# A change to a kernel

A Trainium2 kernel in raw Bass for eight cores. Each change is traced through the code before it is run; then its result is given, and at the end why.

## The inputs

From the reference program:

~~~python
kernel_name = 'mk_dlrm_tower_d1_rec_r8_6d6032'
~~~

The reference program's inputs, by name, type and shape, before any split over the cores:

~~~text
dense_ctx: float32 [1024, 16]
ids: int32 [1024, 39]
tbl_0: float32 [12500, 16]
tbl_1: float32 [12500, 16]
tbl_2: float32 [125000, 16]
tbl_3: float32 [125000, 16]
tbl_4: float32 [12500, 16]
tbl_5: float32 [1000, 16]
tbl_6: float32 [12500, 16]
tbl_7: float32 [1000, 16]
tbl_8: float32 [125000, 16]
tbl_9: float32 [1000, 16]
tbl_10: float32 [125000, 16]
tbl_11: float32 [12500, 16]
tbl_12: float32 [12500, 16]
tbl_13: float32 [12500, 16]
tbl_14: float32 [125000, 16]
tbl_15: float32 [1250, 16]
tbl_16: float32 [125000, 16]
tbl_17: float32 [1000, 16]
tbl_18: float32 [1250, 16]
tbl_19: float32 [12500, 16]
tbl_20: float32 [125000, 16]
tbl_21: float32 [1250, 16]
tbl_22: float32 [1250, 16]
tbl_23: float32 [125000, 16]
tbl_24: float32 [125000, 16]
tbl_25: float32 [125000, 16]
tbl_26: float32 [1250, 16]
tbl_27: float32 [125000, 16]
tbl_28: float32 [1000, 16]
tbl_29: float32 [1250, 16]
tbl_30: float32 [1250, 16]
tbl_31: float32 [12500, 16]
tbl_32: float32 [125000, 16]
tbl_33: float32 [1250, 16]
tbl_34: float32 [1250, 16]
tbl_35: float32 [12500, 16]
tbl_36: float32 [1250, 16]
tbl_37: float32 [125000, 16]
tbl_38: float32 [1000, 16]
W_top1: float32 [272, 512]
b_top1: float32 [512]
W_top2: float32 [512, 256]
b_top2: float32 [256]
W_top3: float32 [256, 1]
L0_rec_W0: float32 [128, 1521, 1]
L0_rec_W1: float32 [128, 4992, 1]
~~~

## The kernel

This version passes the check below.

~~~python
from contextlib import ExitStack
import numpy as np
import concourse.bass as bass
from concourse import mybir
F32 = mybir.dt.float32
F32R = mybir.dt.float32r
BF16 = mybir.dt.bfloat16
I32 = mybir.dt.int32
U16 = mybir.dt.uint16
ALU = mybir.AluOpType
ACT = mybir.ActivationFunctionType
AX = mybir.AxisListType
CORES = 8
P = 128
SETS = 5
BIG = 25
PHASES = (3, 3, 3, 3, 3, 1)
GROUP = 8
OFFSETS = ((0, 3, 11, 29, 0), (0, 2, 9, 14, 1), (0, 2, 6, 22, 15))
PRODUCTS = ((0, 1), (0, 2), (0, 3), (1, 2), (1, 3), (2, 3), (0, 4))
ARRS = len(OFFSETS[0])
KEPT = 3
BLOCKS = len(OFFSETS)
NPROD = len(PRODUCTS)
PROD_RING = 8
BIG_LOW, SMALL_HIGH, SMALL_LOW = 32, 64, 96
LOW_ROWS = P
W1_PIECES = 4
WARM = (6, 6, 6)
SPACE = 160
def pairs_of(nf):
    seen, out = set(), [[None] * BLOCKS for _ in PRODUCTS]
    for t in range(BLOCKS):
        for n, (i, j) in enumerate(PRODUCTS):
            dist = (OFFSETS[t][j] - OFFSETS[t][i]) % nf
            dist = min(dist, nf - dist)
            if dist not in seen:
                seen.add(dist)
                out[n][t] = [((f + OFFSETS[t][i]) % nf, (f + OFFSETS[t][j]) % nf) for f in range(nf)]
    assert seen == set(range(nf // 2 + 1))
    return out
def phase_plan():
    plan, b0, j0 = [], 0, 0
    for groups in PHASES:
        nb = groups * GROUP
        j1 = -(-(b0 + nb) // SETS)
        plan.append((b0, nb, j0, j1 - j0))
        b0, j0 = b0 + nb, j1
    return plan, j0
def small_banks(highs):
    out, f, col = [], 0, 0
    while f < len(highs):
        n = 1
        while n < 3 and f + n < len(highs) and highs[f + n] == highs[f]:
            n += 1
        out.append((f, n, highs[f], col))
        f, col = f + n, col + n * highs[f] * 16
    return out, col
def build(nc, misc_in, idf_in, table, small_in, sels_in, w0_in, w1_in, wt_in, wdense_in, out, highs, NF, D, M1, M2, ND):
    H = P
    KR = BLOCKS * NF
    KG = SETS * BIG
    SMALL = NF - BIG
    NHI = max(highs)
    K1, K2 = M1 // P, M2 // P
    BANKS = 3
    plan, GATHERS = phase_plan()
    NPH = len(PHASES)
    NB = sum(PHASES) * GROUP
    COLS = max(PHASES) * GROUP * D
    GMAX = max(PHASES)
    XF = NF + 1
    HALF_B = GROUP // 2
    HALF_N = HALF_B * XF
    pairs = pairs_of(NF)
    rows = [NF * sum(x is not None for x in blocks) for blocks in pairs]
    banks, SCOLS = small_banks(highs)
    NSB = len(banks)
    HALF_COL = banks[2][3]
    BC = 4
    NBC = -(-SMALL // BC)
    DQ = D // 4
    assert all(x is not None for b, r in zip(pairs, rows) for x in b[:r // NF])
    assert K1 == BANKS + 1 and K2 == 2 and GROUP * D == P and NB == P and COLS <= 448 and GMAX * P <= 512 and GMAX * HALF_N <= 512
    assert NSB == 5 and NBC == 4 and BIG <= 32 and SMALL <= 32 and KG <= P and D == 16
    W_T1, W_T2 = 2 * M1, K1 * M2
    with ExitStack() as ctx:
        def sb(name, shape, dt=F32):
            return ctx.enter_context(nc.sbuf_tensor(name, shape, dt))
        def bank(name):
            return ctx.enter_context(nc.psum_tensor(name, [P, 512], F32))
        def sem(name):
            return ctx.enter_context(nc.semaphore(name))
        misc = sb("misc", [P, GATHERS + 1 + SMALL + 1 + SMALL + HALF_B], I32)
        at = [0]
        def part(n):
            at[0] += n
            return misc[:, at[0] - n:at[0]]
        idx_raw, first_row, ids_b = part(GATHERS), part(1), part(SMALL)
        row_no, number, mask = part(1).bitcast(F32), part(SMALL).bitcast(F32), part(HALF_B).bitcast(F32)
        ids_f = sb("ids_f", [SMALL, NB], I32)
        idx = sb("idx", [P, GATHERS], I32)
        lo_i = sb("lo_i", [SMALL, NB], I32)
        lo_bf = sb("lo_bf", [SMALL, NB], BF16)
        ident_bf = sb("ident_bf", [SMALL, SMALL], BF16)
        hi_i = sb("hi_i", [P, SMALL], I32)
        hi_f = sb("hi_f", [P, SMALL])
        hi_mask = sb("hi_mask", [P, SMALL, NHI])
        onehot = sb("onehot", [P, SMALL, NB])
        small = sb("small", [P, SCOLS])
        masked = [sb(f"masked{k}", [P, n, D, nh]) for k, (f, n, nh, c) in enumerate(banks)]
        es = sb("es", [P, D, 32])
        es_parts = sb("es_parts", [P, 1 + D, 64], F32R)
        xg = sb("xg", [KG, GATHERS, D])
        xg_high = sb("xg_high", [KG, GATHERS, D], F32R)
        xg_low = sb("xg_low", [KG, GATHERS, D], F32R)
        PICKS = SETS * 96
        sels_raw = sb("sels_raw", [P, P + PICKS + ARRS * KR], U16)
        sels = sb("sels", [P, P + PICKS + ARRS * KR], F32R)
        ident = sels[:, 0:P]
        pick_set = sels[0:KG, P:P + PICKS].rearrange("k (s f) -> k s f", f=96)
        sel = sels[:, P + PICKS:P + PICKS + ARRS * KR].rearrange("k (i r) -> k i r", r=KR)
        w0_raw = sb("w0_raw", [KR, 2, NPROD * H])
        w0 = sb("w0", [KR, NPROD * H])
        w1 = sb("w1", [P, NF, H])
        wt = sb("wt", [P, W_T1 + W_T2 + K2 + K2])
        wt1 = wt[:, 0:W_T1].rearrange("p (k n) -> p k n", k=2)
        wt2 = wt[:, W_T1:W_T1 + W_T2].rearrange("p (k n) -> p k n", k=K1)
        wt3 = wt[:, W_T1 + W_T2:W_T1 + W_T2 + K2]
        bt2 = wt[:, W_T1 + W_T2 + K2:W_T1 + W_T2 + 2 * K2]
        dense = sb("dense", [ND + 1, M1 + NB])
        wdense = dense[:, 0:M1]
        dense_t = dense[:, M1:M1 + NB]
        x_parts = sb("x_parts", [P, NB * D], F32R)
        arr = [[sb(f"arr{i}_{p}", [KR, COLS]) for i in range(KEPT)] for p in range(2)]
        prod = sb("prod", [KR, PROD_RING, COLS])
        h1_t = sb("h1_t", [P, GMAX, H])
        xd = [sb(f"xd{p}", [P, GMAX, HALF_B, XF]) for p in range(2)]
        g_sb = sb("g_sb", [H, XF, NB])
        z2 = sb("z2", [H, NB])
        m1 = sb("m1", [P, K1, NB])
        m2 = sb("m2", [P, K2, NB])
        y = sb("y", [1, NB])
        warm = sb("warm", [P, 512], BF16)
        spacer = sb("spacer", [P, GATHERS, SPACE])
        b_x = bank("b_x")
        b_arr = [bank(f"b_arr{i}") for i in range(BANKS)]
        b_l1 = [bank(f"b_l1_{i}") for i in range(2)]
        b_g = [bank(f"b_g{s}") for s in range(2)]
        x_t_out = b_x[:, 0:GMAX * XF].rearrange("p (g f) -> p g f", f=XF)
        b_bc = b_l1 + b_g
        b_small = b_arr + [b_x, b_l1[0]]
        b_str = [b_l1[1], b_g[0], b_g[1], b_arr[0]]
        b_z, b_m1, b_m2, b_y = b_l1[NPH % 2], b_arr + [b_x], b_g, b_l1[(NPH - 1) % 2]
        s_warm = sem("warm_ready")
        s_ids = sem("ids_loaded")
        s_idf = sem("small_ids_loaded")
        s_idx = sem("idx_ready")
        s_small_in = [sem(f"small_tables_loaded{i}") for i in range(2)]
        s_sel_in = sem("selections_loaded")
        s_w0 = sem("w0_loaded")
        s_w1 = sem("w1_loaded")
        s_wt = sem("mlp_weights_loaded")
        s_gather = [sem(f"gathered{p}") for p in range(NPH)]
        s_es0 = sem("es_cleared")
        s_idbf = sem("bf16_identity_ready")
        s_lo = sem("low_ids_ready")
        s_hi = sem("high_mask_ready")
        s_bc = sem("low_ids_spread")
        s_oh = sem("onehot_ready")
        s_rows = sem("small_rows_looked_up")
        s_masked = sem("small_rows_masked")
        s_es = sem("small_fields_ready")
        s_str = sem("small_fields_transposed")
        s_eshi = sem("small_fields_high_ready")
        s_eslo = sem("small_fields_low_ready")
        s_sxa = sem("small_x_copied_by_scalar")
        s_sxv = sem("small_x_copied_by_vector")
        s_idn = sem("identity_and_pick_ready")
        s_sel = sem("selections_ready")
        s_w0r = sem("w0_ready")
        s_ones = sem("xd_ones_ready")
        s_ghi = sem("gathered_high_ready")
        s_glo = sem("gathered_low_ready")
        s_pk = sem("x_picked")
        s_x = sem("x_ready")
        s_arr = sem("arrangement_made")
        s_kept = sem("arrangement_kept")
        s_prod = sem("product_ready")
        s_l1 = sem("product_used")
        s_htc = sem("h1_t_ready")
        s_xt = sem("x_transposed")
        s_xd = sem("xd_ready")
        s_g = sem("g_done")
        s_gc = sem("g_ready")
        s_gc_last = sem("last_g_half_ready")
        s_l2 = sem("layer2_done")
        s_z2 = sem("z2_ready")
        s_m1 = sem("mlp1_done")
        s_m1c = sem("m1_ready")
        s_m2 = sem("mlp2_done")
        s_m2c = sem("m2_second_half_ready")
        s_m2v = sem("m2_first_half_ready")
        s_m3 = sem("mlp3_done")
        s_y = sem("y_ready")
        s_out = sem("out_stored")
        block = ctx.enter_context(nc.Block())
        def cols_of(p):
            return plan[p][1] * D
        def x_cols(p):
            return slice(plan[p][0] * D, plan[p][0] * D + cols_of(p))
        def picked(p):
            c0 = plan[p][0] % SETS * D
            return slice(c0, c0 + cols_of(p))
        def g_out(p, s):
            b0, nb, G = plan[p][0], plan[p][1], PHASES[p]
            dst = g_sb[:, :, b0:b0 + nb].rearrange("q f (g s c) -> q g s c f", s=2, c=HALF_B)[:, :, s]
            return dst, b_g[s][:, 0:G * HALF_N].rearrange("q (g c f) -> q g c f", c=HALF_B, f=XF)
        def small_x(k):
            return (x_parts[SMALL_HIGH:P, :].rearrange("r (b d) -> r d b", d=D)[:, k * DQ:(k + 1) * DQ, :],
                    b_str[k][SMALL_HIGH:P, :].rearrange("r (d b) -> r d b", d=DQ))
        @block.sync
        def _(sp):
            sp.dma_start(misc[:, :], misc_in).then_inc(s_ids, 16)
            for i, c, c1 in ((0, 0, HALF_COL), (1, HALF_COL, SCOLS)):
                sp.dma_start(small[:, c:c1], small_in[:, c:c1]).then_inc(s_small_in[i], 16)
            sp.dma_start(sels_raw[:, :], sels_in).then_inc(s_sel_in, 16)
            sp.dma_start(w0_raw[:, :, :], w0_in).then_inc(s_w0, 16)
            f0 = 0
            for p in range(W1_PIECES):
                sp.wait_ge(s_gather[p], 16 * plan[p][3])
                f1 = NF * (p + 1) // W1_PIECES
                sp.dma_start(w1[:, f0:f1, :], w1_in[:, f0:f1, :]).then_inc(s_w1, 16)
                f0 = f1
            sp.dma_start(wt[:, :], wt_in).then_inc(s_wt, 16)
            sp.dma_start(dense[:, :], wdense_in).then_inc(s_wt, 16)
            sp.wait_ge(s_y, 1)
            sp.dma_start(out.rearrange("n o -> o n"), y[:, :]).then_inc(s_out, 16)
            sp.wait_ge(s_out, 16)
        @block.gpsimd
        def _(pool):
            pool.memset(es[:, :, :], 0.0).then_inc(s_es0, 1)
            pool.memset(es_parts[:, 0, :].bitcast(F32), 0.0).then_inc(s_es0, 1)
            pool.wait_ge(s_idx, 1)
            for p, (b0, nb, j0, jn) in enumerate(plan):
                for j in range(j0, j0 + jn):
                    pool.indirect_dma_start(xg[:, j, :], None, table,
                                            bass.IndirectOffsetOnAxis(ap=idx[0:KG, j:j + 1], axis=0)).then_inc(s_gather[p], 16)
                    pool.memset(spacer[:, j, :], 0.0)
        @block.vector
        def _(dve):
            dve.memset(warm[:, :], 0.0).then_inc(s_warm, 1)
            dve.wait_ge(s_ids, 16)
            dve.tensor_tensor(idx[:, :], idx_raw, first_row.broadcast_to([P, GATHERS]), ALU.add).then_inc(s_idx, 1)
            dve.tensor_scalar(ident_bf[:, :], number[0:SMALL, :], row_no[0:SMALL, :], None, ALU.is_equal).then_inc(s_idbf, 1)
            dve.wait_ge(s_idf, 16)
            dve.tensor_scalar(lo_i[:, :], ids_f[:, :], P - 1, None, ALU.bitwise_and).then_inc(s_lo, 1)
            dve.tensor_scalar(hi_i[:, :], ids_b, 7, None, ALU.logical_shift_right).then_inc(s_hi, 1)
            dve.wait_ge(s_lo, 1)
            dve.tensor_copy(lo_bf[:, :], lo_i[:, :]).then_inc(s_lo, 1)
            dve.wait_ge(s_hi, 1)
            dve.tensor_copy(hi_f[:, :], hi_i[:, :]).then_inc(s_hi, 1)
            dve.wait_ge(s_hi, 2)
            dve.tensor_tensor(hi_mask[:, :, :], hi_f[:, :].unsqueeze(2).broadcast_to([P, SMALL, NHI]),
                              number[:, 0:NHI].unsqueeze(1).broadcast_to([P, SMALL, NHI]), ALU.is_equal).then_inc(s_hi, 1)
            for k in range(NBC):
                dve.wait_ge(s_bc, k + 1)
                f0, f1 = k * BC, min(SMALL, (k + 1) * BC)
                dve.tensor_scalar(onehot[:, f0:f1, :], b_bc[k][:, 0:(f1 - f0) * NB].rearrange("p (f b) -> p f b", b=NB),
                                  row_no, None, ALU.is_equal).then_inc(s_oh, 1)
            def mask_rows(k):
                f, n, nh, c = banks[k]
                dve.wait_ge(s_rows, k + 1)
                if k == 0:
                    dve.wait_ge(s_hi, 3)
                dve.tensor_tensor(masked[k][:, :, :, :], b_small[k][:, 0:n * D * nh].rearrange("p (f d h) -> p f d h", d=D, h=nh),
                                  hi_mask[:, f:f + n, 0:nh].unsqueeze(2).broadcast_to([P, n, D, nh]), ALU.mult).then_inc(s_masked, 1)
            def sum_rows(k):
                f, n, nh, c = banks[k]
                dve.wait_ge(s_masked, k + 1)
                if k == 0:
                    dve.wait_ge(s_es0, 1)
                dve.tensor_reduce(es[:, :, f:f + n].rearrange("p d f -> p f d"), masked[k][:, :, :, :], AX.X, ALU.add).then_inc(s_es, 1)
            mask_rows(0)
            for k in range(1, NSB):
                mask_rows(k)
                sum_rows(k - 1)
            sum_rows(NSB - 1)
            dve.wait_ge(s_eshi, 1)
            dve.tensor_tensor(es_parts[:, 1:, 32:64], es[:, :, :], es_parts[:, 1:, 0:32].bitcast(F32), ALU.subtract).then_inc(s_eslo, 1)
            def split_low(p):
                j0, jn = plan[p][2:]
                dve.wait_ge(s_ghi, p + 1)
                dve.tensor_tensor(xg_low[:, j0:j0 + jn, :], xg[:, j0:j0 + jn, :], xg_high[:, j0:j0 + jn, :].bitcast(F32),
                                  ALU.subtract).then_inc(s_glo, 1)
            split_low(0)
            dve.wait_ge(s_w0, 16)
            dve.tensor_tensor(w0[:, :], w0_raw[:, 0, :], w0_raw[:, 1, :], ALU.add).then_inc(s_w0r, 1)
            for p in range(2):
                dve.tensor_copy(xd[p][:, :, :, NF], mask.unsqueeze(1).broadcast_to([P, GMAX, HALF_B])).then_inc(s_ones, 1)
            def multiply(p, n):
                i, j = PRODUCTS[n]
                N, K, at = cols_of(p), rows[n], NPROD * p + n
                dve.wait_ge(s_kept, KEPT * p + i + 1)
                if i > 0 and j < KEPT:
                    dve.wait_ge(s_kept, KEPT * p + j + 1)
                else:
                    dve.wait_ge(s_arr, ARRS * p + j + 1)
                if at >= PROD_RING:
                    dve.wait_ge(s_l1, at - PROD_RING + 1)
                dve.tensor_tensor(prod[0:K, at % PROD_RING, 0:N], arr[p % 2][i][0:K, 0:N], b_arr[(ARRS * p + j) % BANKS][0:K, 0:N],
                                  ALU.mult).then_inc(s_prod, 1)
            def spread_x(p):
                G = PHASES[p]
                dve.wait_ge(s_xt, p + 1)
                if p >= 2:
                    dve.wait_ge(s_g, p - 1)
                dve.tensor_tensor(xd[p % 2][:, 0:G, :, 0:NF], x_t_out[:, 0:G, 0:NF].unsqueeze(2).broadcast_to([P, G, HALF_B, NF]),
                                  mask.unsqueeze(1).unsqueeze(3).broadcast_to([P, G, HALF_B, NF]), ALU.mult).then_inc(s_xd, 1)
            for k in (1, 3):
                dve.wait_ge(s_str, k + 1)
                dve.tensor_copy(*small_x(k)).then_inc(s_sxv, 1)
            dve.wait_ge(s_ones, 2)
            for p in range(NPH):
                for n in range(3):
                    multiply(p, n)
                spread_x(p)
                multiply(p, 3)
                multiply(p, 4)
                if p + 1 < NPH:
                    split_low(p + 1)
                multiply(p, 5)
                multiply(p, 6)
            dve.wait_ge(s_g, NPH)
            dve.tensor_copy(*g_out(NPH - 1, 1)).then_inc(s_gc_last, 1)
            dve.wait_ge(s_m2, 1)
            dve.tensor_scalar(m2[:, 0, :], b_m2[0][:, 0:NB], bt2[:, 0:1], 0.0, ALU.add, ALU.max).then_inc(s_m2v, 1)
        @block.scalar
        def _(act):
            act.dma_start(ids_f[:, :], idf_in).then_inc(s_idf, 16)
            act.wait_ge(s_sel_in, 16)
            raw, c = sels_raw[:, :].bitcast(BF16), P + PICKS
            act.activation(sels[:, 0:c], raw[:, 0:c], ACT.Copy).then_inc(s_idn, 1)
            act.activation(sels[:, c:], raw[:, c:], ACT.Copy).then_inc(s_sel, 1)
            def split_high(p):
                j0, jn = plan[p][2:]
                act.wait_ge(s_gather[p], 16 * jn)
                act.activation(xg_high[:, j0:j0 + jn, :], xg[:, j0:j0 + jn, :], ACT.Copy).then_inc(s_ghi, 1)
            def copy_x(p):
                act.wait_ge(s_pk, p + 1)
                act.activation(x_parts[0:64, x_cols(p)], b_x[0:64, picked(p)], ACT.Copy).then_inc(s_x, 1)
            def keep(p, i):
                N = cols_of(p)
                if i == 0:
                    act.wait_ge(s_arr, ARRS * p + 1)
                else:
                    act.wait_ge(s_prod, NPROD * p + PRODUCTS.index((0, i)) + 1)
                if p >= 2:
                    act.wait_ge(s_prod, NPROD * (p - 1))
                act.activation(arr[p % 2][i][:, 0:N], b_arr[(ARRS * p + i) % BANKS][0:KR, 0:N], ACT.Copy).then_inc(s_kept, 1)
            def copy_h1_t(p):
                G = PHASES[p]
                act.wait_ge(s_l1, NPROD * (p + 1))
                if p >= 1:
                    act.wait_ge(s_g, p)
                act.activation(h1_t[:, 0:G, :], b_l1[p % 2][:, 0:G * P].rearrange("p (g h) -> p g h", h=P), ACT.Copy).then_inc(s_htc, 1)
            def copy_g(p, halves=2):
                act.wait_ge(s_g, p + 1)
                for s in range(halves):
                    act.activation(*g_out(p, s), ACT.Copy).then_inc(s_gc, 1)
            split_high(0)
            act.wait_ge(s_es, NSB)
            act.activation(es_parts[:, 1:, 0:32], es[:, :, :], ACT.Copy).then_inc(s_eshi, 1)
            for k in (0, 2):
                act.wait_ge(s_str, k + 1)
                act.activation(*small_x(k), ACT.Copy).then_inc(s_sxa, 1)
            for p in range(NPH):
                copy_x(p)
                keep(p, 0)
                if p >= 1:
                    copy_h1_t(p - 1)
                keep(p, 1)
                keep(p, 2)
                if p + 1 < NPH:
                    split_high(p + 1)
                if p >= 1:
                    copy_g(p - 1)
            copy_h1_t(NPH - 1)
            copy_g(NPH - 1, 1)
            act.wait_ge(s_l2, 1)
            act.activation(z2[:, :], b_z[:, 0:NB], ACT.Copy).then_inc(s_z2, 1)
            for k in range(K1):
                act.wait_ge(s_m1, k + 1)
                act.activation(m1[:, k, :], b_m1[k][:, 0:NB], ACT.Relu).then_inc(s_m1c, 1)
            act.wait_ge(s_m2, 2)
            act.activation(m2[:, 1, :], b_m2[1][:, 0:NB], ACT.Relu, bias=bt2[:, 1:2]).then_inc(s_m2c, 1)
            act.wait_ge(s_m3, 1)
            act.activation(y[:, :], b_y[0:1, 0:NB], ACT.Copy).then_inc(s_y, 1)
        @block.tensor
        def _(pe):
            def spare(times, to):
                for _ in range(times):
                    pe.matmul(to[:, :], warm[:, 0:P], warm[:, :], start=True, stop=True)
            def spread_low_ids():
                pe.wait_ge(s_idbf, 1)
                pe.wait_ge(s_lo, 2)
                for k in range(NBC):
                    for f in range(k * BC, min(SMALL, (k + 1) * BC)):
                        m = pe.matmul(b_bc[k][:, f % BC * NB:(f % BC + 1) * NB], ident_bf[:, f:f + 1].broadcast_to([SMALL, P]), lo_bf[:, :],
                                      start=True, stop=True)
                    m.then_inc(s_bc, 1)
            def look_up_small():
                for k, (f, n, nh, c) in enumerate(banks):
                    pe.wait_ge(s_small_in[0 if k < 2 else 1], 16)
                    pe.wait_ge(s_oh, -(-(f + n) // BC))
                    if k == 4:
                        pe.wait_ge(s_oh, 1)
                    w = nh * D
                    for i in range(n):
                        m = pe.matmul(b_small[k][:, i * w:(i + 1) * w], onehot[:, f + i, :], small[:, c + i * w:c + (i + 1) * w],
                                      start=True, stop=True)
                    m.then_inc(s_rows, 1)
            def transpose_small():
                pe.wait_ge(s_idn, 1)
                pe.wait_ge(s_es0, 2)
                pe.wait_ge(s_eslo, 1)
                for k in range(4):
                    for d in range(DQ):
                        two = es_parts[:, k * DQ + d:k * DQ + d + 2, :].rearrange("b d c -> b (d c)")
                        m = pe.matmul(b_str[k][:, d * NB:(d + 1) * NB], two, ident, start=True, stop=True)
                    m.then_inc(s_str, 1)
            def free_bank(at):
                if at < BANKS:
                    return
                q, k = divmod(at - BANKS, ARRS)
                if k < KEPT:
                    pe.wait_ge(s_kept, KEPT * q + k + 1)
                if k > 0:
                    pe.wait_ge(s_prod, NPROD * q + max(n for n, ij in enumerate(PRODUCTS) if ij[1] == k) + 1)
            def pick(p):
                b0, nb, j0, jn = plan[p]
                if p >= 1:
                    pe.wait_ge(s_xd, p)
                pe.wait_ge(s_glo, p + 1)
                first = b0 // SETS
                for s in range(SETS):
                    js = [j for j in range(first, j0 + jn) if b0 <= SETS * j + s < b0 + nb]
                    if not js:
                        continue
                    view = b_x[0:64, 0:6 * SETS * D].rearrange("k (j s d) -> k j s d", s=SETS, d=D)
                    to = view[:, js[0] - first:js[-1] + 1 - first, s, :]
                    pe.matmul(to, pick_set[:, s, 32:96], xg_high[:, js[0]:js[-1] + 1, :], start=True, stop=False)
                    m = pe.matmul(to, pick_set[:, s, 0:64], xg_low[:, js[0]:js[-1] + 1, :], start=False, stop=True)
                m.then_inc(s_pk, 1)
            def arrange(p, i):
                at = ARRS * p + i
                free_bank(at)
                pe.wait_ge(s_x, p + 1)
                N = cols_of(p)
                pe.matmul(b_arr[at % BANKS][0:KR, 0:N], sel[:, i, :], x_parts[:, x_cols(p)], start=True, stop=True).then_inc(s_arr, 1)
            def transpose_x(p):
                c0 = plan[p][0] * D
                pe.wait_ge(s_x, p + 1)
                for g in range(PHASES[p]):
                    m = pe.matmul(x_t_out[:, g, :], x_parts[:, c0 + g * P:c0 + (g + 1) * P], sel[:, 0, 0:XF], start=True, stop=True)
                m.then_inc(s_xt, 1)
            def layer1(p, n):
                if n == 0 and p >= 2:
                    pe.wait_ge(s_htc, p - 1)
                pe.wait_ge(s_prod, NPROD * p + n + 1)
                K, at = rows[n], NPROD * p + n
                for g in range(PHASES[p]):
                    m = pe.matmul(b_l1[p % 2][:, g * H:(g + 1) * H], prod[0:K, at % PROD_RING, g * P:(g + 1) * P], w0[0:K, n * H:(n + 1) * H],
                                  start=(n == 0 and g == 0), stop=(n == NPROD - 1 and g == PHASES[p] - 1))
                m.then_inc(s_l1, 1)
            def contract_d(p):
                pe.wait_ge(s_xd, p + 1)
                pe.wait_ge(s_htc, p + 1)
                if p >= 1:
                    pe.wait_ge(s_gc, 2 * p)
                half = P // 2
                for g in range(PHASES[p]):
                    for s in range(2):
                        r = slice(half * s, half * (s + 1))
                        m = pe.matmul(b_g[s][:, g * HALF_N:(g + 1) * HALF_N], h1_t[r, g, :],
                                      xd[p % 2][r, g, :, :].rearrange("p c f -> p (c f)"), start=True, stop=True)
                m.then_inc(s_g, 1)
            def tower_dense():
                pe.wait_ge(s_wt, 32)
                pe.wait_ge(s_prod, NPROD * NPH)
                pe.wait_ge(s_xd, NPH)
                for k in range(K1):
                    pe.matmul(b_m1[k][:, 0:NB], wdense[:, k * P:(k + 1) * P], dense_t, start=True, stop=False)
            def tower():
                pe.wait_ge(s_w1, 16 * W1_PIECES)
                pe.wait_ge(s_gc, 2 * NPH - 1)
                pe.wait_ge(s_gc_last, 1)
                for f in range(NF):
                    m = pe.matmul(b_z[:, 0:NB], w1[:, f, :], g_sb[:, f, :], start=(f == 0), stop=(f == NF - 1))
                m.then_inc(s_l2, 1)
                for k in range(K1):
                    pe.matmul(b_m1[k][:, 0:NB], wt1[:, 0, k * P:(k + 1) * P], g_sb[:, NF, :], start=False, stop=False)
                pe.wait_ge(s_z2, 1)
                for k in range(K1):
                    pe.matmul(b_m1[k][:, 0:NB], wt1[:, 1, k * P:(k + 1) * P], z2[:, :], start=False, stop=True).then_inc(s_m1, 1)
                for i in range(K1):
                    pe.wait_ge(s_m1c, i + 1)
                    for k in range(K2):
                        m = pe.matmul(b_m2[k][:, 0:NB], wt2[:, i, k * P:(k + 1) * P], m1[:, i, :], start=(i == 0), stop=(i == K1 - 1))
                        if i == K1 - 1:
                            m.then_inc(s_m2, 1)
                for i in range(K2):
                    pe.wait_ge(s_m2v if i == 0 else s_m2c, 1)
                    m = pe.matmul(b_y[0:1, 0:NB], wt3[:, i:i + 1], m2[:, i, :], start=(i == 0), stop=(i == K2 - 1))
                m.then_inc(s_m3, 1)
            pe.wait_ge(s_warm, 1)
            spare(WARM[0], b_x)
            spread_low_ids()
            spare(WARM[1], b_x)
            look_up_small()
            spare(WARM[2], b_l1[1])
            transpose_small()
            pick(0)
            pe.wait_ge(s_sel, 1)
            pe.wait_ge(s_sxa, 2)
            pe.wait_ge(s_sxv, 2)
            for p in range(NPH):
                if p >= 1:
                    pick(p)
                    layer1(p - 1, 4)
                    layer1(p - 1, 5)
                arrange(p, 0)
                arrange(p, 1)
                transpose_x(p)
                if p >= 1:
                    layer1(p - 1, 6)
                arrange(p, 2)
                arrange(p, 3)
                if p == 0:
                    pe.wait_ge(s_w0r, 1)
                layer1(p, 0)
                if p >= 1:
                    contract_d(p - 1)
                layer1(p, 1)
                arrange(p, 4)
                layer1(p, 2)
                layer1(p, 3)
            for n in range(4, NPROD):
                layer1(NPH - 1, n)
            contract_d(NPH - 1)
            tower_dense()
            tower()
def kernel(**inputs):
    import numpy as _np
    import concourse.bacc as _bacc
    from concourse.bass_utils import run_bass_kernel_spmd as _run
    a = {k: _np.asarray(v) for k, v in inputs.items()}
    n, NF = a["ids"].shape
    D = a["tbl_0"].shape[1]
    H = a["L0_rec_W0"].shape[0]
    M1, M2 = a["W_top2"].shape
    ND = a["dense_ctx"].shape[1]
    NB = n // CORES
    KR = BLOCKS * NF
    SMALL = NF - BIG
    plan, gathers = phase_plan()
    f32 = _np.float32
    sizes = [a[f"tbl_{f}"].shape[0] for f in range(NF)]
    order = sorted(range(NF), key=lambda f: -sizes[f])
    ids = a["ids"][:, order]
    tables = [a[f"tbl_{f}"] for f in order]
    highs = [-(-t.shape[0] // P) for t in tables[BIG:]]
    table = _np.concatenate(tables[:BIG], axis=0)
    first = _np.cumsum([0] + [t.shape[0] for t in tables[:BIG - 1]]).astype(_np.int32)
    assert table.shape[0] < 2 ** 24
    blocks = []
    for t, nh in zip(tables[BIG:], highs):
        full = _np.zeros((nh * P, D), f32)
        full[:t.shape[0]] = t
        blocks.append(full.reshape(nh, P, D).transpose(1, 2, 0).reshape(P, D * nh))
    small = _np.concatenate(blocks, axis=1)
    where = _np.minimum(_np.arange(gathers)[None] * SETS + _np.arange(SETS)[:, None], NB - 1)
    pick_set = _np.zeros((P, SETS, 96), f32)
    for s in range(SETS):
        for f in range(BIG):
            pick_set[s * BIG + f, s, 32 + f] = 1
    sel = _np.zeros((P, ARRS, KR), f32)
    assert all(o[0] == 0 for o in OFFSETS)
    for t in range(BLOCKS):
        for f in range(NF):
            for i in range(ARRS):
                field = (f + OFFSETS[t][i]) % NF
                if field < BIG:
                    sel[field, i, t * NF + f] = 1
                    sel[BIG_LOW + field, i, t * NF + f] = 1
                else:
                    sel[SMALL_HIGH + field - BIG, i, t * NF + f] = 1
                    sel[SMALL_LOW + field - BIG, i, t * NF + f] = 1
    w0 = a["L0_rec_W0"].reshape(H, NF, NF).transpose(1, 2, 0)[order][:, order]
    w0_pairs = _np.zeros((KR, 2, NPROD, H), f32)
    for m, parts in enumerate(pairs_of(NF)):
        for t, part in enumerate(parts):
            for f, (p, q) in enumerate(part or []):
                w0_pairs[t * NF + f, 0, m] = w0[p, q]
                if p != q:
                    w0_pairs[t * NF + f, 1, m] = w0[q, p]
    w1 = _np.ascontiguousarray(a["L0_rec_W1"].reshape(H, NF, H)[:, order].transpose(2, 1, 0))
    def by_partition(w):
        return w.reshape(-1, P, w.shape[-1]).transpose(1, 0, 2).reshape(P, -1)
    wt = _np.concatenate([by_partition(a["W_top1"][0:2 * P]), by_partition(a["W_top2"]), by_partition(a["W_top3"]),
                          a["b_top2"].reshape(-1, P).T], axis=1)
    wt1_dense = _np.concatenate([a["W_top1"][2 * P:], a["b_top1"][None]], axis=0)
    half = GROUP // 2
    strips = (_np.arange(P)[:, None] // D % half == _np.arange(half)[None]).astype(f32)
    numbers = _np.concatenate([_np.arange(P, dtype=f32)[:, None], _np.tile(_np.arange(SMALL, dtype=f32)[None], (P, 1)), strips], axis=1)
    sels = _np.concatenate([_np.eye(P, dtype=f32), pick_set.reshape(P, -1), sel.reshape(P, -1)], axis=1)
    sels = _np.ascontiguousarray((_np.ascontiguousarray(sels).view(_np.uint32) >> 16).astype(_np.uint16))
    maps = []
    for c in range(CORES):
        mine = ids[c * NB:(c + 1) * NB].astype(_np.int32)
        idx = _np.zeros((P, gathers + 1 + SMALL), _np.int32)
        idx[:SETS * BIG, :gathers] = mine[where][:, :, :BIG].transpose(0, 2, 1).reshape(SETS * BIG, gathers)
        idx[:SETS * BIG, gathers] = _np.tile(first, SETS)
        idx[:, gathers + 1:] = mine[:, BIG:]
        misc = _np.concatenate([idx, _np.ascontiguousarray(numbers).view(_np.int32)], axis=1)
        dense = _np.concatenate([a["dense_ctx"][c * NB:(c + 1) * NB].T, _np.ones((1, NB), f32)], axis=0)
        maps.append({
            "misc": _np.ascontiguousarray(misc), "idf": _np.ascontiguousarray(mine[:, BIG:].T), "table": table,
            "small": _np.ascontiguousarray(small), "sels": sels, "w0": w0_pairs.reshape(KR, 2, NPROD * H), "w1": w1,
            "wt": _np.ascontiguousarray(wt), "wdense": _np.ascontiguousarray(_np.concatenate([wt1_dense, dense], axis=1)),
        })
    nc = _bacc.Bacc("TRN2", target_bir_lowering=False)
    aps = [nc.dram_tensor(f"in_{k}", v.shape, mybir.dt.from_np(v.dtype), kind="ExternalInput").ap() for k, v in maps[0].items()]
    out = nc.dram_tensor("out_y", (NB, 1), F32, kind="ExternalOutput").ap()
    build(nc, *aps, out, highs, NF, D, M1, M2, ND)
    r = _run(nc, [{f"in_{k}": v for k, v in m.items()} for m in maps], core_ids=list(range(CORES)))
    return _np.concatenate([r.results[c]["out_y"] for c in range(CORES)], axis=0)
~~~

## The check

Each version is built for the chip and then run in the instruction-level simulator with its race detector on. The run must end, and the outputs must be finite and agree with the reference within bounds. A version can fail by a data race, a semaphore race, a deadlock, NaN or inf, wrong values, a read of memory that it has not written, or a refusal by the build. The simulator fills memory that was never written with NaN and refuses most reads of bytes that still belong to an earlier tile.

## Change 1, to the kernel above

~~~diff
--- before.py
+++ after.py
@@ -26,8 +26,9 @@
 BIG_LOW, SMALL_HIGH, SMALL_LOW = 32, 64, 96
 LOW_ROWS = P
 W1_PIECES = 4
-WARM = (6, 6, 6)
+WARM = (6, 12, 4)
 SPACE = 160
+FAR = 2.0 ** 127
 def pairs_of(nf):
     seen, out = set(), [[None] * BLOCKS for _ in PRODUCTS]
     for t in range(BLOCKS):
@@ -56,12 +57,18 @@
         out.append((f, n, highs[f], col))
         f, col = f + n, col + n * highs[f] * 16
     return out, col
-def build(nc, misc_in, idf_in, table, small_in, sels_in, w0_in, w1_in, wt_in, wdense_in, out, highs, NF, D, M1, M2, ND):
+def far_columns(highs, D):
+    cols, c = {}, 0
+    for nh in sorted(set(highs)):
+        cols[nh] = c
+        c += D * nh
+    return cols, c
+def build(nc, misc_in, idf_in, early_in, table, small_in, sels_in, w0_in, w1_in, wt_in, wdense_in, out, highs, NF, D, M1, M2, ND):
     H = P
     KR = BLOCKS * NF
     KG = SETS * BIG
     SMALL = NF - BIG
-    NHI = max(highs)
+    far_cols, NFAR = far_columns(highs, D)
     K1, K2 = M1 // P, M2 // P
     BANKS = 3
     plan, GATHERS = phase_plan()
@@ -91,35 +98,37 @@
             return ctx.enter_context(nc.psum_tensor(name, [P, 512], F32))
         def sem(name):
             return ctx.enter_context(nc.semaphore(name))
-        misc = sb("misc", [P, GATHERS + 1 + SMALL + 1 + SMALL + HALF_B], I32)
+        misc = sb("misc", [P, GATHERS + 1 + SMALL + 1 + 32 + HALF_B], I32)
         at = [0]
         def part(n):
             at[0] += n
             return misc[:, at[0] - n:at[0]]
         idx_raw, first_row, ids_b = part(GATHERS), part(1), part(SMALL)
-        row_no, number, mask = part(1).bitcast(F32), part(SMALL).bitcast(F32), part(HALF_B).bitcast(F32)
+        row_no, number, mask = part(1).bitcast(F32), part(32).bitcast(F32), part(HALF_B).bitcast(F32)
         ids_f = sb("ids_f", [SMALL, NB], I32)
         idx = sb("idx", [P, GATHERS], I32)
         lo_i = sb("lo_i", [SMALL, NB], I32)
         lo_bf = sb("lo_bf", [SMALL, NB], BF16)
-        ident_bf = sb("ident_bf", [SMALL, SMALL], BF16)
+        early = sb("early", [P, P + NFAR], U16)
+        ident_bf = early[:, 0:P].bitcast(BF16)
+        far = {nh: early[:, P + c:P + c + D * nh].bitcast(BF16) for nh, c in far_cols.items()}
         hi_i = sb("hi_i", [P, SMALL], I32)
         hi_f = sb("hi_f", [P, SMALL])
-        hi_mask = sb("hi_mask", [P, SMALL, NHI])
+        hi_hot = sb("hi_hot", [P, SMALL, 32], BF16)
+        hi_hot_t = sb("hi_hot_t", [P, NBC, NB], BF16)
         onehot = sb("onehot", [P, SMALL, NB])
         small = sb("small", [P, SCOLS])
-        masked = [sb(f"masked{k}", [P, n, D, nh]) for k, (f, n, nh, c) in enumerate(banks)]
-        es = sb("es", [P, D, 32])
+        es = sb("es", [P, D, SMALL])
         es_parts = sb("es_parts", [P, 1 + D, 64], F32R)
         xg = sb("xg", [KG, GATHERS, D])
         xg_high = sb("xg_high", [KG, GATHERS, D], F32R)
         xg_low = sb("xg_low", [KG, GATHERS, D], F32R)
         PICKS = SETS * 96
-        sels_raw = sb("sels_raw", [P, P + PICKS + ARRS * KR], U16)
-        sels = sb("sels", [P, P + PICKS + ARRS * KR], F32R)
-        ident = sels[:, 0:P]
-        pick_set = sels[0:KG, P:P + PICKS].rearrange("k (s f) -> k s f", f=96)
-        sel = sels[:, P + PICKS:P + PICKS + ARRS * KR].rearrange("k (i r) -> k i r", r=KR)
+        sels_raw = sb("sels_raw", [P, PICKS + ARRS * KR], U16)
+        sels = sb("sels", [P, PICKS + ARRS * KR], F32R)
+        ident = sb("ident", [P, P], F32R)
+        pick_set = sels[0:KG, 0:PICKS].rearrange("k (s f) -> k s f", f=96)
+        sel = sels[:, PICKS:PICKS + ARRS * KR].rearrange("k (i r) -> k i r", r=KR)
         w0_raw = sb("w0_raw", [KR, 2, NPROD * H])
         w0 = sb("w0", [KR, NPROD * H])
         w1 = sb("w1", [P, NF, H])
@@ -150,6 +159,7 @@
         x_t_out = b_x[:, 0:GMAX * XF].rearrange("p (g f) -> p g f", f=XF)
         b_bc = b_l1 + b_g
         b_small = b_arr + [b_x, b_l1[0]]
+        b_hi = b_x
         b_str = [b_l1[1], b_g[0], b_g[1], b_arr[0]]
         b_z, b_m1, b_m2, b_y = b_l1[NPH % 2], b_arr + [b_x], b_g, b_l1[(NPH - 1) % 2]
         s_warm = sem("warm_ready")
@@ -163,20 +173,22 @@
         s_wt = sem("mlp_weights_loaded")
         s_gather = [sem(f"gathered{p}") for p in range(NPH)]
         s_es0 = sem("es_cleared")
-        s_idbf = sem("bf16_identity_ready")
+        s_early = sem("early_loaded")
         s_lo = sem("low_ids_ready")
-        s_hi = sem("high_mask_ready")
+        s_hi = sem("high_onehot_ready")
+        s_ht = sem("high_onehot_transposed")
+        s_htk = sem("high_onehot_kept")
         s_bc = sem("low_ids_spread")
         s_oh = sem("onehot_ready")
         s_rows = sem("small_rows_looked_up")
-        s_masked = sem("small_rows_masked")
         s_es = sem("small_fields_ready")
         s_str = sem("small_fields_transposed")
         s_eshi = sem("small_fields_high_ready")
         s_eslo = sem("small_fields_low_ready")
         s_sxa = sem("small_x_copied_by_scalar")
         s_sxv = sem("small_x_copied_by_vector")
-        s_idn = sem("identity_and_pick_ready")
+        s_idn = sem("identity_ready")
+        s_pick = sem("pick_ready")
         s_sel = sem("selections_ready")
         s_w0r = sem("w0_ready")
         s_ones = sem("xd_ones_ready")
@@ -239,20 +251,24 @@
             sp.wait_ge(s_out, 16)
         @block.gpsimd
         def _(pool):
-            pool.memset(es[:, :, :], 0.0).then_inc(s_es0, 1)
-            pool.memset(es_parts[:, 0, :].bitcast(F32), 0.0).then_inc(s_es0, 1)
+            pool.memset(es_parts[:, :, :].bitcast(F32), 0.0).then_inc(s_es0, 1)
             pool.wait_ge(s_idx, 1)
             for p, (b0, nb, j0, jn) in enumerate(plan):
                 for j in range(j0, j0 + jn):
                     pool.indirect_dma_start(xg[:, j, :], None, table,
                                             bass.IndirectOffsetOnAxis(ap=idx[0:KG, j:j + 1], axis=0)).then_inc(s_gather[p], 16)
-                    pool.memset(spacer[:, j, :], 0.0)
+                    if p >= 1:
+                        pool.memset(spacer[:, j, :], 0.0)
+                if p == 0:
+                    pool.wait_ge(s_sel_in, 16)
+                    raw = sels_raw[:, :].bitcast(BF16)
+                    pool.tensor_copy(sels[:, 0:PICKS], raw[:, 0:PICKS]).then_inc(s_pick, 1)
+                    pool.tensor_copy(sels[:, PICKS:], raw[:, PICKS:]).then_inc(s_sel, 1)
         @block.vector
         def _(dve):
             dve.memset(warm[:, :], 0.0).then_inc(s_warm, 1)
             dve.wait_ge(s_ids, 16)
             dve.tensor_tensor(idx[:, :], idx_raw, first_row.broadcast_to([P, GATHERS]), ALU.add).then_inc(s_idx, 1)
-            dve.tensor_scalar(ident_bf[:, :], number[0:SMALL, :], row_no[0:SMALL, :], None, ALU.is_equal).then_inc(s_idbf, 1)
             dve.wait_ge(s_idf, 16)
             dve.tensor_scalar(lo_i[:, :], ids_f[:, :], P - 1, None, ALU.bitwise_and).then_inc(s_lo, 1)
             dve.tensor_scalar(hi_i[:, :], ids_b, 7, None, ALU.logical_shift_right).then_inc(s_hi, 1)
@@ -261,41 +277,33 @@
             dve.wait_ge(s_hi, 1)
             dve.tensor_copy(hi_f[:, :], hi_i[:, :]).then_inc(s_hi, 1)
             dve.wait_ge(s_hi, 2)
-            dve.tensor_tensor(hi_mask[:, :, :], hi_f[:, :].unsqueeze(2).broadcast_to([P, SMALL, NHI]),
-                              number[:, 0:NHI].unsqueeze(1).broadcast_to([P, SMALL, NHI]), ALU.is_equal).then_inc(s_hi, 1)
+            dve.tensor_tensor(hi_hot[:, :, :], hi_f[:, :].unsqueeze(2).broadcast_to([P, SMALL, 32]),
+                              number.unsqueeze(1).broadcast_to([P, SMALL, 32]), ALU.is_equal).then_inc(s_hi, 1)
             for k in range(NBC):
                 dve.wait_ge(s_bc, k + 1)
                 f0, f1 = k * BC, min(SMALL, (k + 1) * BC)
                 dve.tensor_scalar(onehot[:, f0:f1, :], b_bc[k][:, 0:(f1 - f0) * NB].rearrange("p (f b) -> p f b", b=NB),
                                   row_no, None, ALU.is_equal).then_inc(s_oh, 1)
-            def mask_rows(k):
+            def take_rows(k):
                 f, n, nh, c = banks[k]
                 dve.wait_ge(s_rows, k + 1)
-                if k == 0:
-                    dve.wait_ge(s_hi, 3)
-                dve.tensor_tensor(masked[k][:, :, :, :], b_small[k][:, 0:n * D * nh].rearrange("p (f d h) -> p f d h", d=D, h=nh),
-                                  hi_mask[:, f:f + n, 0:nh].unsqueeze(2).broadcast_to([P, n, D, nh]), ALU.mult).then_inc(s_masked, 1)
-            def sum_rows(k):
+                dve.tensor_reduce(es[:, :, f:f + n].rearrange("p d f -> p f d"),
+                                  b_small[k][:, 0:n * D * nh].rearrange("p (f d h) -> p f d h", d=D, h=nh), AX.X, ALU.max).then_inc(s_es, 1)
+            def small_low(k):
                 f, n, nh, c = banks[k]
-                dve.wait_ge(s_masked, k + 1)
-                if k == 0:
-                    dve.wait_ge(s_es0, 1)
-                dve.tensor_reduce(es[:, :, f:f + n].rearrange("p d f -> p f d"), masked[k][:, :, :, :], AX.X, ALU.add).then_inc(s_es, 1)
-            mask_rows(0)
+                dve.wait_ge(s_eshi, k + 1)
+                dve.tensor_tensor(es_parts[:, 1:, 32 + f:32 + f + n], es[:, :, f:f + n], es_parts[:, 1:, f:f + n].bitcast(F32),
+                                  ALU.subtract).then_inc(s_eslo, 1)
+            take_rows(0)
             for k in range(1, NSB):
-                mask_rows(k)
-                sum_rows(k - 1)
-            sum_rows(NSB - 1)
-            dve.wait_ge(s_eshi, 1)
-            dve.tensor_tensor(es_parts[:, 1:, 32:64], es[:, :, :], es_parts[:, 1:, 0:32].bitcast(F32), ALU.subtract).then_inc(s_eslo, 1)
+                take_rows(k)
+                small_low(k - 1)
+            small_low(NSB - 1)
             def split_low(p):
                 j0, jn = plan[p][2:]
                 dve.wait_ge(s_ghi, p + 1)
                 dve.tensor_tensor(xg_low[:, j0:j0 + jn, :], xg[:, j0:j0 + jn, :], xg_high[:, j0:j0 + jn, :].bitcast(F32),
                                   ALU.subtract).then_inc(s_glo, 1)
-            split_low(0)
-            dve.wait_ge(s_w0, 16)
-            dve.tensor_tensor(w0[:, :], w0_raw[:, 0, :], w0_raw[:, 1, :], ALU.add).then_inc(s_w0r, 1)
             for p in range(2):
                 dve.tensor_copy(xd[p][:, :, :, NF], mask.unsqueeze(1).broadcast_to([P, GMAX, HALF_B])).then_inc(s_ones, 1)
             def multiply(p, n):
@@ -320,6 +328,10 @@
             for k in (1, 3):
                 dve.wait_ge(s_str, k + 1)
                 dve.tensor_copy(*small_x(k)).then_inc(s_sxv, 1)
+                if k == 1:
+                    split_low(0)
+            dve.wait_ge(s_w0, 16)
+            dve.tensor_tensor(w0[:, :], w0_raw[:, 0, :], w0_raw[:, 1, :], ALU.add).then_inc(s_w0r, 1)
             dve.wait_ge(s_ones, 2)
             for p in range(NPH):
                 for n in range(3):
@@ -338,10 +350,11 @@
         @block.scalar
         def _(act):
             act.dma_start(ids_f[:, :], idf_in).then_inc(s_idf, 16)
-            act.wait_ge(s_sel_in, 16)
-            raw, c = sels_raw[:, :].bitcast(BF16), P + PICKS
-            act.activation(sels[:, 0:c], raw[:, 0:c], ACT.Copy).then_inc(s_idn, 1)
-            act.activation(sels[:, c:], raw[:, c:], ACT.Copy).then_inc(s_sel, 1)
+            act.dma_start(early[:, :], early_in).then_inc(s_early, 16)
+            act.wait_ge(s_early, 16)
+            act.activation(ident[:, :], ident_bf, ACT.Copy).then_inc(s_idn, 1)
+            act.wait_ge(s_ht, 1)
+            act.activation(hi_hot_t[:, :, :], b_hi[:, :].rearrange("p (k b) -> p k b", b=NB), ACT.Copy).then_inc(s_htk, 1)
             def split_high(p):
                 j0, jn = plan[p][2:]
                 act.wait_ge(s_gather[p], 16 * jn)
@@ -368,9 +381,11 @@
                 act.wait_ge(s_g, p + 1)
                 for s in range(halves):
                     act.activation(*g_out(p, s), ACT.Copy).then_inc(s_gc, 1)
+            act.wait_ge(s_es0, 1)
+            for k, (f, n, nh, c) in enumerate(banks):
+                act.wait_ge(s_es, k + 1)
+                act.activation(es_parts[:, 1:, f:f + n], es[:, :, f:f + n], ACT.Copy).then_inc(s_eshi, 1)
             split_high(0)
-            act.wait_ge(s_es, NSB)
-            act.activation(es_parts[:, 1:, 0:32], es[:, :, :], ACT.Copy).then_inc(s_eshi, 1)
             for k in (0, 2):
                 act.wait_ge(s_str, k + 1)
                 act.activation(*small_x(k), ACT.Copy).then_inc(s_sxa, 1)
@@ -402,32 +417,39 @@
                 for _ in range(times):
                     pe.matmul(to[:, :], warm[:, 0:P], warm[:, :], start=True, stop=True)
             def spread_low_ids():
-                pe.wait_ge(s_idbf, 1)
+                pe.wait_ge(s_early, 16)
                 pe.wait_ge(s_lo, 2)
                 for k in range(NBC):
                     for f in range(k * BC, min(SMALL, (k + 1) * BC)):
-                        m = pe.matmul(b_bc[k][:, f % BC * NB:(f % BC + 1) * NB], ident_bf[:, f:f + 1].broadcast_to([SMALL, P]), lo_bf[:, :],
+                        m = pe.matmul(b_bc[k][:, f % BC * NB:(f % BC + 1) * NB], ident_bf[0:SMALL, f:f + 1].broadcast_to([SMALL, P]), lo_bf[:, :],
                                       start=True, stop=True)
                     m.then_inc(s_bc, 1)
+            def transpose_high():
+                pe.wait_ge(s_hi, 3)
+                for k in range(NBC):
+                    hot = hi_hot[:, k * BC:min(SMALL, (k + 1) * BC), :].rearrange("b f h -> b (f h)")
+                    r = 32 * min(BC, SMALL - k * BC)
+                    m = pe.matmul(b_hi[0:r, k * NB:(k + 1) * NB], hot, ident_bf, start=True, stop=True)
+                m.then_inc(s_ht, 1)
             def look_up_small():
+                pe.wait_ge(s_htk, 1)
                 for k, (f, n, nh, c) in enumerate(banks):
                     pe.wait_ge(s_small_in[0 if k < 2 else 1], 16)
                     pe.wait_ge(s_oh, -(-(f + n) // BC))
-                    if k == 4:
-                        pe.wait_ge(s_oh, 1)
                     w = nh * D
                     for i in range(n):
-                        m = pe.matmul(b_small[k][:, i * w:(i + 1) * w], onehot[:, f + i, :], small[:, c + i * w:c + (i + 1) * w],
-                                      start=True, stop=True)
+                        to = b_small[k][:, i * w:(i + 1) * w]
+                        r = 32 * ((f + i) % BC)
+                        pe.matmul(to, onehot[:, f + i, :], small[:, c + i * w:c + (i + 1) * w], start=True, stop=False)
+                        m = pe.matmul(to, hi_hot_t[r:r + 32, (f + i) // BC, :], far[nh][r:r + 32, :], start=False, stop=True)
                     m.then_inc(s_rows, 1)
             def transpose_small():
                 pe.wait_ge(s_idn, 1)
-                pe.wait_ge(s_es0, 2)
-                pe.wait_ge(s_eslo, 1)
+                pe.wait_ge(s_eslo, NSB)
                 for k in range(4):
                     for d in range(DQ):
                         two = es_parts[:, k * DQ + d:k * DQ + d + 2, :].rearrange("b d c -> b (d c)")
-                        m = pe.matmul(b_str[k][:, d * NB:(d + 1) * NB], two, ident, start=True, stop=True)
+                        m = pe.matmul(b_str[k][:, d * NB:(d + 1) * NB], two, ident[:, :], start=True, stop=True)
                     m.then_inc(s_str, 1)
             def free_bank(at):
                 if at < BANKS:
@@ -516,10 +538,12 @@
             pe.wait_ge(s_warm, 1)
             spare(WARM[0], b_x)
             spread_low_ids()
-            spare(WARM[1], b_x)
+            transpose_high()
+            spare(WARM[1], b_arr[0])
             look_up_small()
             spare(WARM[2], b_l1[1])
             transpose_small()
+            pe.wait_ge(s_pick, 1)
             pick(0)
             pe.wait_ge(s_sel, 1)
             pe.wait_ge(s_sxa, 2)
@@ -612,9 +636,16 @@
     wt1_dense = _np.concatenate([a["W_top1"][2 * P:], a["b_top1"][None]], axis=0)
     half = GROUP // 2
     strips = (_np.arange(P)[:, None] // D % half == _np.arange(half)[None]).astype(f32)
-    numbers = _np.concatenate([_np.arange(P, dtype=f32)[:, None], _np.tile(_np.arange(SMALL, dtype=f32)[None], (P, 1)), strips], axis=1)
-    sels = _np.concatenate([_np.eye(P, dtype=f32), pick_set.reshape(P, -1), sel.reshape(P, -1)], axis=1)
-    sels = _np.ascontiguousarray((_np.ascontiguousarray(sels).view(_np.uint32) >> 16).astype(_np.uint16))
+    numbers = _np.concatenate([_np.arange(P, dtype=f32)[:, None], _np.tile(_np.arange(32, dtype=f32)[None], (P, 1)), strips], axis=1)
+    far_cols, nfar = far_columns(highs, D)
+    far = _np.zeros((P, nfar), f32)
+    for nh, c in far_cols.items():
+        for r in range(0, P, 32):
+            far[r:r + nh, c:c + D * nh] = -FAR * (1 - _np.tile(_np.eye(nh, dtype=f32), (1, D)))
+    def bf16_bits(x):
+        return _np.ascontiguousarray((_np.ascontiguousarray(x).view(_np.uint32) >> 16).astype(_np.uint16))
+    sels = bf16_bits(_np.concatenate([pick_set.reshape(P, -1), sel.reshape(P, -1)], axis=1))
+    early = bf16_bits(_np.concatenate([_np.eye(P, dtype=f32), far], axis=1))
     maps = []
     for c in range(CORES):
         mine = ids[c * NB:(c + 1) * NB].astype(_np.int32)
@@ -625,7 +656,7 @@
         misc = _np.concatenate([idx, _np.ascontiguousarray(numbers).view(_np.int32)], axis=1)
         dense = _np.concatenate([a["dense_ctx"][c * NB:(c + 1) * NB].T, _np.ones((1, NB), f32)], axis=0)
         maps.append({
-            "misc": _np.ascontiguousarray(misc), "idf": _np.ascontiguousarray(mine[:, BIG:].T), "table": table,
+            "misc": _np.ascontiguousarray(misc), "idf": _np.ascontiguousarray(mine[:, BIG:].T), "early": early, "table": table,
             "small": _np.ascontiguousarray(small), "sels": sels, "w0": w0_pairs.reshape(KR, 2, NPROD * H), "w1": w1,
             "wt": _np.ascontiguousarray(wt), "wdense": _np.ascontiguousarray(_np.concatenate([wt1_dense, dense], axis=1)),
         })
~~~

### Trace

1. The diff in order.
 - `WARM` becomes (6, 12, 4); `FAR` is 2^127; `far_columns` gives each distinct `nh` a range of D*nh columns.
 - `build` gains `early_in` after `idf_in`; `NHI` goes.
 - `number` widens from SMALL to 32 columns of `misc`.
 - `ident_bf` and `far` become views of the DMA'd `early`; `hi_hot`, `hi_hot_t` and `ident` are new; `masked` and `hi_mask` go; `es` shrinks to [P, D, SMALL]; `sels` loses its identity.
 - `b_hi = b_x`. Semaphores `s_early`, `s_ht`, `s_htk`, `s_pick` are new; `s_idbf` and `s_masked` go.
 - GpSimd clears all of `es_parts`, skips `spacer` in phase 0 and makes `sels`.
 - VectorE makes `hi_hot`, takes rows by a max, splits low parts per bank, and does `split_low(0)` and `w0` later.
 - ScalarE loads `early`, copies `ident` and `hi_hot_t`, and splits high parts per bank.
 - TensorE gains `transpose_high`, an accumulating second matmul in the lookup, a spare on `b_arr[0]`, and a wait on `s_pick`.
 - Host arrays follow.

2. Argument order and shapes. The map runs misc, idf, early, table, small, sels, w0, w1, wt, wdense, which is the order of `build`. Host `numbers` has 1 + 32 + 4 columns, and `misc` takes `1`, `32`, `HALF_B` = 4. The host's early width is 128 + nfar, and the buffer is `P + NFAR` from the same function. With NF = 39 (which satisfies the asserts) SMALL is 14 and NBC is 4. Space: the `masked` buffers disappear, and the new buffers are about 1 KiB each or less. These agree.

3. Does the mask arithmetic select the right value? `small` has columns d*nh + h. `far[r + h', d*nh + h]` is -2^127 where h differs from h', and -0 where equal, since `_np.tile(eye, (1, D))` repeats per d. Row h' of `hi_hot_t` is 1 only where the sample's high id is h'. The sum is the looked-up value at the right h, and value − 2^127 elsewhere. The value is exact and max picks it. 2^127 is exact in bf16, so truncating to 16 bits loses nothing, and rounding near −2^127 stays finite. Zeros times −2^127 are zero. No infinity arises.

4. Which rows feed it? `transpose_high` for k = 0 transposes fields 0..3 × 32 highs to rows 0..127; row 32*(f%4) + h is field f. The lookup uses `r = 32 * ((f + i) % BC)` and column block `(f + i) // BC`: field 7 gives r = 96, block 1; field 13 gives r = 32, block 3. These match.

5. Is all of `b_hi` written before ScalarE reads `b_hi[:, :]`? Block k = 3 writes only 64 rows when SMALL is 14. Yet `spare(WARM[0], b_x)` wrote [128, 512] of zeros there earlier on TensorE. The four `start=True` matmuls clear bits, not data, as the Trainium skill's PSUM page states. So rows 64..127 of block 3 are zero, and unused anyway.

6. Accumulation groups. Each field issues start=True then start=False on the same columns before the next field's start=True clears the bank's bits. No second group is open then, so the add holds. Matmuls are both fp32 then both bf16, into fp32 PSUM.

7. Are row tiles at r = 96 legal, and can two collide in one bank? The skill's TensorE page allows start partitions 0/32/64/96. The collision warned of is between two different row tiles of one tiling mode; here a full 128-row matmul lies between any two 32-row ones in a bank, and TensorE matmuls start and complete in program order. The skill does not describe a collision between a full-height matmul and a row tile. Some residual risk stays.

8. Banks. `transpose_high` uses `b_x` after a spare on the same engine. ScalarE reads `b_x` while the spare writes `b_arr[0]`, a different bank. `look_up_small` waits `s_htk` ≥ 1 before `b_x` becomes `b_small[3]`. Bank 4 is `b_l1[0]`, formerly `b_bc[0]`; `s_oh` ≥ 1 is already waited at k = 0. The spare on `b_l1[1]` follows a wait for `s_oh` = ceil(14/4) = 4. `b_str[3]` = `b_arr[0]` is read by `take_rows(0)`, covered by `s_eslo` ≥ 5.

9. `es` and `es_parts`. ScalarE waits `s_es0` ≥ 1, then `s_es` ≥ k + 1, and writes columns f..f+n. VectorE waits `s_eshi` ≥ k + 1, which carries both its own `es` write's completion and the clear, then writes columns 32 + f. The last trip is `small_low(4)`, so `s_eslo` reaches 5, the count waited. Columns 14..31 and 46..63 come from the memset. `s_es0` now counts one, and no wait for 2 remains. Concurrent accesses of ScalarE and VectorE to `es` name different columns.

10. Cycles. VectorE makes `hi_hot` before waiting on `s_bc`; TensorE spreads, transposes (`s_hi` ≥ 3), then waits for ScalarE, which waits only `s_early` and `s_ht`. Per-bank `s_rows`, `s_es`, `s_eshi`, `s_eslo` run one way. `split_low(0)` sits after `s_str` ≥ 2 and needs `s_ghi`, which ScalarE raises before its own `small_x(0)`. TensorE raises all four `s_str` before `pick(0)` waits `s_glo`. `w0` needs only its DMA, and TensorE's wait for `s_w0r` comes after arrangements needing `s_kept`, `s_x`; ScalarE's `keep(0, 0)` needs only `s_arr`. No cycle closes.

11. `sels`. GpSimd waits `s_sel_in` ≥ 16, copies SBUF bf16 to F32R, and touches no PSUM. `pick(0)` waits `s_pick`, and arrangements wait `s_sel`. `ident` is covered by `s_idn`. GpSimd's copies read nothing that another Pool instruction wrote. Phase 0's dropped `spacer` writes have no reader.

12. Forecast. No fault was found. The riskiest new access is the 32-row accumulating matmul on `hi_hot_t[r:r + 32, ...]`; its data is ordered by `pe.wait_ge(s_htk, 1)`, and its bank sharing by program order. A pass is expected.

Verdict before the run: it passes the check (chance of passing: 85 in 100).

### Result

The version failed with a data race.

~~~text
PsumBankConflict: PSUM bank conflict (core 0): PE WRITE(b_arr0) and the earlier PE WRITE(b_arr0) both use PSUM bank 1, partitions 0-31, and nothing orders them: the earlier instruction is PE instruction #38 and engine PE is only synchronized with PE instructions through #24. PSUM collision: two Tensor Engine matmuls from different row tiles (stationary operands at SBUF partitions 0 and 32, tiling mode 32x128) write the same PSUM bank quadrant (partitions 0-127 and 0-127) without ordering. The PE array runs different row tiles of one tiling mode concurrently; on trn2 this is NRT error 1004 (PSUM_COLLISION) at 4 or more fp32 columns per matmul and silently wrong sums at 1-2 columns.
Prior Instruction I-608 :  PE Matmult out=[dt.float32@b_arr0_set:[[512, 128], [1, 160]]] in=[dt.bfloat16@early_set+256:[[416, 32], [1, 160]], dt.bfloat16@hi_hot_t_set:[[512, 32], [1, 128]]] start_tensor_calc=False stop_tensor_calc=True tile_size=(32, 128) tile_position=(0, 0) 
Current Instruction I-610 :  PE Matmult out=[dt.float32@b_arr0_set+160:[[512, 128], [1, 160]]] in=[dt.bfloat16@early_set+13568:[[416, 32], [1, 160]], dt.bfloat16@hi_hot_t_set+16384:[[512, 32], [1, 128]]] start_tensor_calc=False stop_tensor_calc=True tile_size=(32, 128) tile_position=(32, 0) 
~~~

## Trying a fix

The message names two TensorE writes to `b_arr0`: the earlier one at columns 0 to 159 from stationary partition 0, the current one at +160 from partition 32, both in tiling mode 32x128. They are fields 0 and 1 of bank 0, where `r = 32 * ((f + i) % BC)` is 0, then 32. The changed line `hi_hot_t[r:r + 32, (f + i) // BC, :]` made these row tiles. Step 7 relied on program order and the full-height matmul between them, but the check takes neither as ordering these two row tiles on one bank. No wait lies between them; TensorE is known synchronized only through #24. The same slip recurs at every later field of all five banks. A repair can make each row tile wait for the preceding one's completion in its bank. Doing so beside the matmul covers every bank and leaves the mask data unchanged; banks need no order between themselves.

~~~diff
--- before.py
+++ after.py
@@ -182,4 +182,5 @@
         s_oh = sem("onehot_ready")
         s_rows = sem("small_rows_looked_up")
+        s_far = sem("small_row_tile_done")
         s_es = sem("small_fields_ready")
         s_str = sem("small_fields_transposed")
@@ -442,5 +443,9 @@
                         r = 32 * ((f + i) % BC)
                         pe.matmul(to, onehot[:, f + i, :], small[:, c + i * w:c + (i + 1) * w], start=True, stop=False)
+                        if i > 0:
+                            pe.wait_ge(s_far, f - k + i)
                         m = pe.matmul(to, hi_hot_t[r:r + 32, (f + i) // BC, :], far[nh][r:r + 32, :], start=False, stop=True)
+                        if i < n - 1:
+                            m.then_inc(s_far, 1)
                     m.then_inc(s_rows, 1)
             def transpose_small():
~~~

Before field i of bank k, earlier banks have given `f - k` increments and this bank i, so `f - k + i` is reached exactly by the preceding row tile, and no later increment precedes the wait. The last tile of a bank keeps its single `s_rows` increment. One semaphore is added and no wait cycle can form. The remaining risk is a fault elsewhere in the change that this early stop hid, such as in the later transposes or copies. Chance of passing: 85 in 100.

The patched version passed the check.

The pass confirms that the waits on `s_far` remove the reported conflict and hide no further fault that the check finds; the patched version was not run on a chip. It cures the fault: each later row tile in a bank waits for the preceding one to complete. It keeps the whole mask scheme. No other place needs mending: `contract_d` sends its two row halves to different banks.

## Why change 1 failed

The deciding rule is in the message and in the Trainium skill's PSUM page: different row tiles may not access one bank at the same time, and software has to synchronize them. Disjoint columns give no protection, since the conflict goes by bank × quadrant. Before the change each lookup was one matmul with the full-height `onehot` as stationary operand, so the lookups issued no row tiles. Whether the intervening full-array matmul would keep two of them apart on silicon was not run.

The trace in hindsight. Step 7 asked the right question, "can two collide in one bank?", and closed it with "a full 128-row matmul lies between any two 32-row ones in a bank, and TensorE matmuls start and complete in program order". That order is not the synchronization that the rule leaves to software. Printed evidence was enough: `32 * ((f + i) % BC)` changes from one field to the next, while `to` stays in `b_small[k]`, shared by up to three fields, and no wait stood inside the field loop. Step 12 repeated the error by resting bank sharing on "program order". The patched version keeps steps 3, 4 and 6 as they are, and its pass bears them out. Step 8's same-engine reuse of `b_x` also holds, since the stationary operands of the spare and of `transpose_high` both span all 128 partitions.

To carry over. When a change adds matmuls whose stationary operand starts at 0, 32, 64 or 96 with fewer than 128 rows, list the start partition of each one per PSUM bank and output quadrant. Two row tiles of one tiling mode with different starts that write the same bank and quadrant need a wait that covers the first one's completion, directly or through other waits, or an explicit drain, before the second, whatever their columns or program order.
